# A change to a kernel

A Trainium2 kernel in raw Bass. Each change is traced through the code before it is run; then its result is given, and at the end why.

## The inputs

The reference program's inputs, by name, type and shape:

~~~text
x: float32 [64, 64, 128]
ctx_1024: float32 [64, 64, 128]
g_xattn: float32 [2]
g_ffn: float32 [2]
L0_xattn_Wq: float32 [128, 128]
L0_xattn_Wk: float32 [128, 128]
L0_xattn_Wv: float32 [128, 128]
L0_xattn_Wo: float32 [128, 128]
L0_ffn_ln1_w: float32 [2, 128]
L0_ffn_ln1_b: float32 [2, 128]
L0_ffn_ln2_w: float32 [2, 128]
L0_ffn_ln2_b: float32 [2, 128]
L0_ffn_wq: float32 [2, 128, 128]
L0_ffn_wk: float32 [2, 128, 128]
L0_ffn_wv: float32 [2, 128, 128]
L0_ffn_wo: float32 [2, 128, 128]
L0_ffn_bq: float32 [2, 128]
L0_ffn_bk: float32 [2, 128]
L0_ffn_bv: float32 [2, 128]
L0_ffn_bo: float32 [2, 128]
L0_ffn_gate_w: float32 [2, 128, 8]
L0_ffn_gate_b: float32 [2, 8]
L0_ffn_e_w1: float32 [2, 8, 128, 512]
L0_ffn_e_b1: float32 [2, 8, 512]
L0_ffn_e_w2: float32 [2, 8, 512, 128]
L0_ffn_e_b2: float32 [2, 8, 128]
L1_xattn_Wi_w: float32 [8, 384]
L1_xattn_Wi_b: float32 [8]
L1_xattn_Wf_w: float32 [8, 384]
L1_xattn_Wf_b: float32 [8]
L1_xattn_gn_w: float32 [128]
L1_xattn_gn_b: float32 [128]
L1_ffn_weight_int8: int8 [128, 128]
L1_ffn_weight_scale: float32 [128, 1]
L1_ffn_bias: float32 [128]
~~~

## The kernel

This version passes the check below. Parts that the changes do not touch are left out, as marked.

~~~python
from contextlib import ExitStack
import concourse.bass as bass
from concourse import mybir
P = 128
NSEQ, SEQ, D = 64, 64, 128
TOK = NSEQ * SEQ
NT = TOK // P
SPT = P // SEQ
HEADS, HD = 16, 8
MH, MHD = 8, 16
NE, DFF = 8, 512
CH = DFF // P
BLK = 512
NB = TOK // BLK
SUB = BLK // P
LAYERS = 2
L_SCORES, L_WEIGH, L_OUT = 4, 5, 6
KM_HEADS = 4
ROWGROUPS = HEADS // KM_HEADS
VBUFS = 4
QT = 2
NCH = 4
CHT = NT // NCH
QW = QT * P
TURN = P
NTURN = (2 * TOK + (TURN - 1) * NE) // TURN
YROWS = NTURN * TURN
XBUFS = 4
PIECES = 8
COLS = 2 * NT // PIECES
STRIDE = PIECES // 2
ACT_COLS = 3
HALF_ROW = TOK // 2
ITEMS = 2 * NSEQ
QUAD = 4
QN = QUAD * SEQ
NQUAD = (ITEMS + (QUAD - 1) * NE) // QUAD
PLACES = QUAD * NQUAD
EPS = 1e-5
NEG = -1e30
MAGIC = 12582912.0
GROUP = 2
NGROUP = NT // GROUP
LAND = 3
# ... lines 45 to 50 stand in the diff
TERMS = 3
ROW_M = SEQ
ROW_A = ROW_M + TERMS * SPT
ROWS_IN = 3 * P // 4
SPREADS = TERMS * (SPT + 1)
VCOLS = 48
PAD = 96
DVE_LAST = 4
ROW0_PAIRS = 3.0
F32 = mybir.dt.float32
BF16 = mybir.dt.bfloat16
F16 = mybir.dt.float16
I8 = mybir.dt.int8
U32 = mybir.dt.uint32
I32 = mybir.dt.int32
ALU = mybir.AluOpType
ACT = mybir.ActivationFunctionType
AXX = mybir.AxisListType.X
def seen(eng, sem, value):
    if isinstance(value, int) and value <= 0:
        return
    eng.wait_ge(sem, value)
def capped(value, most):
    return min(value, most) if isinstance(value, int) else value
def arrived(t, par, each):
    return (t - par) * (each // 2) + each
def pipeline(eng, steps, n=NT, unroll=4):
    last = max(step[0] for step in steps)
    head = (last + unroll) // unroll * unroll
    def call(step, t, k):
        step[1](t, k % 2, *(k % buffers for buffers in step[2:]))
    for i in range(head):
        for step in steps:
            if i >= step[0]:
                call(step, i - step[0], i - step[0])
    with eng.Fori(head // unroll, n // unroll, 1) as turn:
        i0 = turn * unroll
        for u in range(unroll):
            for step in steps:
                call(step, i0 + (u - step[0]), u - step[0])
    for i in range(n // unroll * unroll, n + last):
        for step in steps:
# ... lines 93 to 106 left out
def chained(eng, segments, hooks=(), n=NT, unroll=4, opening=8):
# ... lines 108 to 120 left out
    def rolled(seg, begin, end):
        with eng.Fori(begin // unroll, end // unroll, 1) as turn:
            i0 = turn * unroll
# ... lines 124 to 141 left out
def build(nc, A, out):
    with ExitStack() as ctx:
# ... lines 144 to 200 left out
        before = sb("before", [NSEQ, NSEQ])
# ... lines 202 to 221 left out
        ctx_dup = sb("ctx_dup", [P, DUPS, D])
# ... lines 223 to 227 left out
        v17 = sb("v17", [P, DUPS, MH * (MHD + 1) + VCOLS])
# ... lines 229 to 244 left out
        probs = work[:, 2048:4096].rearrange("p (b n) -> p b n", b=2)
# ... lines 246 to 305 left out
        ctil = probs[:, :, 512:1024]
# ... lines 307 to 334 left out
        ps_s3 = ps_s[:, :].rearrange("p (r n) -> p r n", r=2)
        ps_xa3 = ps_xa[:, :].rearrange("p (r n) -> p r n", r=2)
        names = """weights_loaded b2b_loaded ffn_w_loaded pool_const setup_t setup_copied dve_setup
        bn_done stat_link vare_ready rstd_ready xn_ready xt_ready xts_ready ctx_used
        log_ready scores_begun proj_ready v_proj k_ready qk_ready kbd_ready vbd_ready scores_ready max_ready shifted_ready probs_ready
        pt_ready pts_ready yt_ready yts_ready o_ready recip_ready y_ready outp_ready x_updated bias_added
# ... lines 341 to 344 left out
        csum_ps gi_ready lsig_ready gate_step at_ps mt_ps nm_ready a_ready d_ready ctil_ready qcopy_ready col_ready sum_ready cent_ready sqsum_ready gained emd_ready
# ... lines 346 to 348 left out
        S = {n: sem(n) for n in names.split()}
# ... lines 350 to 374 left out
        NORM1 = MLSTM + ACT_GROUPS * SUB
        FIRST, EARLY = NT // 4, 20
        CH_CROSS, CH_CROSS2, CH_EARLY, CH_LATE, CH_PRE0, CH_SELF1 = range(6)
        CH_PRE1, CH_M0, CH_M1, CH_N0, CH_N1 = (CH_SELF1 + NGROUP + k for k in range(5))
        AT_MEANS, AT_ROOT, AT_RSTD = NT - 2, NT - 1, NT
        AT_MEANS2, AT_ROOT2, AT_RSTD2 = NT + 7, NT + 8, NT + 9
        ATT = {"x": 0, 0: NT, 1: 2 * NT, "m": 3 * NT}
# ... lines 382 to 395 left out
        XD = (NB - ACT_GROUPS) * SUB
# ... lines 397 to 440 left out
        def _(sp):
            x3 = x_res[:, :].rearrange("p (t d) -> p t d", d=D)
            def x_load(q):
                a, b = q * (NT // 4), (q + 1) * (NT // 4)
                sp.dma_start(x3[:, a:b, :], x_v[:, a:b, :]).then_inc(x_loaded[q], 16)
            def late_loads(k):
                for dst, src in small_loads[k * LATE_EACH:(k + 1) * LATE_EACH]:
                    sp.dma_start(dst, src).then_inc(S["late_loaded"], 16)
            def ctx_load(base):
                def fn(t, par):
                    seen(sp, S["ctx_used"], base + t - 1)
                    sp.dma_start(ctx_in[:, par, :], ctx_v[bass.ds(t, 1), :, :].rearrange("a p d -> p (a d)")
                                 ).then_inc(ctx_loaded[par], 16)
                return fn
            def dup_load(t, par, slot):
                seen(sp, S["vb16_ready"], t + 1 - DUPS)
                sp.dma_start(ctx_dup[:, slot, :], ctx_v[bass.ds(t, 1), :, :].rearrange("a p d -> p (a d)")
                             ).then_inc(dup_loaded[slot], 16)
            def keep_terms(g):
                for j in range(TERMS):
                    sp.wait_ge(S["gate_step"], SPLIT(g) - 2 * (TERMS - 1 - j))
                    sp.dma_start(am_d[g, :, j, :, :, :].rearrange("p b s n -> p (b s n)"),
                                 terms[:, g, j, :, :].rearrange("p b n -> p (b n)")).then_inc(term_kept[j], 16)
            def spread(g, n):
                sp.wait_ge(filled[g], FILL0 + 32)
                keep_terms(g)
                for j in range(n):
                    sp.wait_ge(term_kept[j], KEPT[j] + 16 * (g + 1))
                    spread_term(sp, g, j, am_spread[g])
            def expert_load(l):
                sp.dma_start(w1[:, :, :], A["L0_ffn_e_w1"][l, :, :, :].rearrange("e d f -> d e f")
                             ).then_inc(S["ffn_w_loaded"], 16)
                sp.dma_start(w2[:, :, :, :], A["L0_ffn_e_w2"][l, :, :, :].rearrange("e (c p) d -> p e c d", p=P)
                             ).then_inc(S["ffn_w_loaded"], 16)
            first_ctx = ctx_load(0)
            x_load(0)
            first_ctx(0, 0)
            first_ctx(1, 1)
            for q in range(1, 4):
                x_load(q)
            for t in range(2, 2 * SUB):
                first_ctx(t, t % 2)
                late_loads(t - 2)
            sp.dma_start(b2b[:, :, :], A["L0_ffn_e_b2"][0:1, :, :].to_broadcast([P, NE, D])
                         ).then_inc(S["b2b_loaded"], 16)
            with sp.Fori(SUB, NT // 2, 1) as turn:
                for u in range(2):
                    first_ctx(turn * 2 + u, u)
            expert_load(0)
            sp.wait_ge(S["xn_ready"], PRE0 + NT)
            sp.dma_start(x_d.rearrange("(t p) d -> p t d", p=P), h_t.rearrange("p (t d) -> p t d", d=D)
                         ).then_inc(S["xa_stored"], 16)
            def turn_store(t, par, slot_):
                sp.wait_ge(S["turn_y"], t + 1)
                sp.dma_start(y_d[bass.ds(t * TURN, TURN), :], ty[:, slot_, :]).then_inc(y_stored[slot_], 16)
            pipeline(sp, [(0, turn_store, XBUFS)], NTURN)
            sp.wait_ge(S["second_done"], NT)
            for half in range(2):
                a, b = half * (NT // 2), (half + 1) * (NT // 2)
                sp.dma_start(ctx_rows[:, a * D:b * D].rearrange("p (a d) -> p a d", d=D),
                             ctx_v[a:b, :, :].rearrange("a p d -> p a d")).then_inc(ctx_loaded[half], 16)
            expert_load(1)
            sp.wait_ge(S["quad_out"], NQUAD)
            def fill_rhs(g):
                sp.dma_start(rhs_all[0:ROWS_IN, g * HALF:(g + 1) * HALF, :],
                             rhs_const[0:ROWS_IN, :, :].rearrange("p h n -> p (h n)").unsqueeze(1)
                             .to_broadcast([ROWS_IN, HALF, MH * SEQ])).then_inc(filled[g], 16)
            def fill_lhs(g):
                sp.dma_start(lhs_all[0:ROWS_IN, g * HALF * P:(g + 1) * HALF * P].rearrange("p (t c) -> p t c", c=P),
                             lhs_const[0:ROWS_IN, :].unsqueeze(1).to_broadcast([ROWS_IN, HALF, P])).then_inc(filled[g], 16)
            fill_rhs(0)
            for t in range(DUPS):
                dup_load(t, t % 2, t)
            sp.wait_ge(S["rows_ps"], NB)
            fill_lhs(0)
# ... lines 516 to 524 stand in the diff
                sp.wait_ge(S["o3_ready"], t + 1)
                sp.dma_start(out_v[bass.ds(t, 1), :, :, :].rearrange("a p v d -> p (a v) d"),
                             x_res[:, bass.ds(t * QW, QW)].rearrange("p (v d) -> p v d", v=QT)
                             ).then_inc(S["out_stored"], 16)
            pipeline(sp, [(0, store)], NT // QT)
            sp.wait_ge(S["out_stored"], 16 * (NT // QT))
        @block.gpsimd
        def _(pool):
            n = [0]
            def fresh(ins):
                n[0] += 1
                ins.then_inc(S["pool_const"], 1)
                pool.wait_ge(S["pool_const"], n[0])
            def select(ap, pattern, base, mult, cmp=ALU.is_ge, fill=0.0):
                fresh(pool.affine_select(out=ap, in_=ap, compare_op=cmp, fill=fill, base=base,
                                         pattern=pattern, channel_multiplier=mult))
            fresh(pool.memset(ident[:, :], 0.0))
            select(ident[:, :], [[-1, P]], 0, 1, ALU.not_equal, 1.0)
            fresh(pool.memset(ones_row[:, :], 1.0))
            fresh(pool.memset(wg_wide[:, :, :], 0.0))
            fresh(pool.memset(gate_wide[:, :], 0.0))
            CONSTS.append(n[0])
            def head_mask(buf, hh, hd, width, rows_):
                for part_no in range(P // rows_):
                    part = buf[part_no * rows_:(part_no + 1) * rows_, :, :]
                    fresh(pool.memset(part, 1.0))
                    select(part, [[-hd, hh], [0, width]], 0, 1)
                    select(part, [[hd, hh], [0, width]], hd - 1, -1)
            fresh(pool.memset(vst[:, :, :, :, :, :], 0.0))
            for half in range(2):
                for b in range(VBUFS):
                    fresh(pool.memset(vst[half * 64:(half + 1) * 64, b, :, :, half, HD:HD + 1], 1.0))
            CONSTS.append(n[0])
            head_mask(kmask, KM_HEADS, HD, SEQ, KM_HEADS * HD)
            def routing_constants():
                fresh(pool.memset(ident_pad[:, :], 0.0))
                select(identb[:, :], [[-1, P]], 0, 1, ALU.not_equal, 1.0)
                fresh(pool.memset(causal[:, :, :], 0.0))
                for half in range(2):
                    part = causal[half * 64:(half + 1) * 64, :, :]
                    select(part, [[0, 8], [-1, SEQ]], 0, 1, ALU.is_ge, NEG)
# ... lines 566 to 645 left out
            def kbd_after_scores(t, par):
                pool.wait_ge(S["scores_ready"], ATT[1] + t)
                kbd_step(ATT[1])(t, par)
# ... lines 649 to 661 left out
            chained(pool, [[(2, kbd_step(ATT["x"])), None], [(2, kbd_step(ATT[0])), (4, inner_step)]])
# ... lines 663 to 688 left out
            def operands(t, par, slot):
                pool.wait_ge(dup_loaded[slot], (t - slot) * (16 // DUPS) + DUP0 + 16)
                seen(pool, S["o_ready"], ATT["m"] + t + 1 - DUPS)
                seen(pool, S["scores_ready"], ATT["m"] + t - 1)
# ... lines 693 to 705 left out
            pipeline(pool, [(0, operands, DUPS), (6, gain)])
# ... lines 707 to 721 left out
        def _(act):
# ... lines 723 to 742 left out
            def evac_t(base, l, vk, both):
                def fn(t, par):
                    act.wait_ge(S["xt_ready"], TB[base] + t + 1)
                    seen(act, S["v_proj"], ATT[base] + t)
# ... lines 747 to 753 left out
            def evac_qk(base, l):
                def fn(t, par):
                    act.wait_ge(S["proj_ready"], ATT[base] + t + 1)
                    if l is None and isinstance(t, int):
                        take_over(t)
                    seen(act, S["scores_ready"], ATT[base] + t - 1)
# ... lines 760 to 771 left out
            def evac_v(base):
                def fn(t, par, slot):
                    act.wait_ge(S["v_proj"], ATT[base] + t + 1)
# ... lines 775 to 780 left out
            def exp_step(base):
                def fn(t, par):
                    act.wait_ge(S["shifted_ready"], ATT[base] + t + 1)
                    for half in range(2):
                        part = slice(512 * half, 512 * half + 512)
                        nc.scalar.activation(probs[:, par, part], shifted[:, par, part], ACT.Exp, scale=HD ** -0.5
                                             ).then_inc(S["probs_ready"], 1)
                return fn
            def evac_pt(base, half):
                def fn(t, par):
                    act.wait_ge(S["pt_ready"], 2 * ATT[base] + 2 * t + 1 + half)
                    nc.scalar.copy(probs_t[:, par, 512 * half:512 * half + 512], ps_v[:, :]).then_inc(S["pts_ready"], 1)
                return fn
            def evac_yt(base):
                def fn(t, par):
                    act.wait_ge(S["yt_ready"], ATT[base] + t + 1)
# ... lines 797 to 880 left out
            for g in range(NB):
                seq_affine(g)
                if g + 2 < NB:
                    context_copy(g + 2)
            route_exp(1, NSEQ, 1)
            nc.scalar.preload_act_table_set("gelu_and_others")
            def first_weights(t, par):
                seen(act, S["quad_hid"], t - 1)
                e = act.value_load(expert_of[0:1, bass.ds(t, 1)], min_val=0, max_val=NE - 1)
                nc.scalar.copy(w1s[:, par, :].unsqueeze(1), w1[:, bass.ds(e, 1), :])
                seen(act, S["quad_gelu"], t - 1)
                nc.scalar.copy(b1s[:, par, :], vec_t[:, bass.ds(e * CH + (14 + NE * CH), CH)]
                               ).then_inc(S["w1s_ready"], 1)
            def quad_gelu(t, par):
                act.wait_ge(S["quad_hid"], t + 1)
                seen(act, S["quad_out"], t - 1)
                for c in range(CH):
                    i = nc.scalar.activation(gels[:, par, c * QN:(c + 1) * QN], (ps_s, ps_t)[par][:, c * QN:(c + 1) * QN],
                                             ACT.Gelu, bias=b1s[:, par, c:c + 1])
                i.then_inc(S["quad_gelu"], 1)
            act.wait_ge(S["ffn_w_loaded"], 16 * 4)
            act.wait_ge(S["tables_ready"], 1)
            pipeline(act, [(2, quad_gelu), (0, first_weights)], NQUAD, 2)
            nc.scalar.preload_act_table_set("natural_log_exp_and_others")
            def m_norm(g):
                for t in range(g * SUB, (g + 1) * SUB):
                    nc.scalar.activation(tile(work, t), tile(x_res, t), ACT.Identity, bias=nbias[:, t:t + 1],
                                         scale=rstd[:, t:t + 1]).then_inc(S["xn_ready"], 1)
            def x_copy(g):
                act.wait_ge(S["xg_tr"], g + 1)
                nc.scalar.copy(h_t[:, g * BLK:(g + 1) * BLK], (ps_x, ps_a)[g % 2][:, :]).then_inc(S["xg_sb"], 1)
            row_root(CH_M0, 0, NT // 2)
            act.wait_ge(S["nbias_ready"], 3)
            m_norm(0)
            m_norm(1)
            def softplus(g):
                part = gtmp[:, g * HALF:(g + 1) * HALF, :]
                act.wait_ge(S["gate_link"], g + 1)
                nc.scalar.activation(part, part, ACT.Exp).then_inc(S["gexp_ready"], 1)
                act.wait_ge(S["gexp_ready"], g + 1)
                nc.scalar.activation(part, part, ACT.Ln, bias=1.0).then_inc(S["gln_ready"], 1)
            x_copy(0)
            m_norm(2)
            row_root(CH_M1, NT // 2, NT)
            for g in range(1, NB - 2):
                x_copy(g)
            softplus(0)
            x_copy(NB - 2)
            x_copy(NB - 1)
            softplus(1)
            act.wait_ge(filled[0], FILL0 + 32)
            act.wait_ge(term_kept[TERMS - 1], KEPT[TERMS - 1] + 16)
            spread_term(nc.scalar, 0, TERMS - 1, act_spread)
            def queries(t, par):
                seen(act, S["scores_ready"], ATT["m"] + t - 1)
                for h in range(2):
                    i = nc.scalar.activation(km16[:, par, :, h, :], h_t[:, bass.ds(t * P, P)].rearrange("p (s k) -> p s k", s=SPT),
                                             ACT.Copy, scale=kmask4[:, h, 0:1])
                i.then_inc(S["kbd_ready"], 1)
            def decay_exp(t, par):
                act.wait_ge(S["a_ready"], t + 1)
                seen(act, S["ctil_ready"], t - 1)
                nc.scalar.activation(probs[:, par, 0:512], ps_t[:, par * 512:(par + 1) * 512], ACT.Exp).then_inc(S["d_ready"], 1)
            def copy_col(t, par):
                act.wait_ge(S["o_ready"], ATT["m"] + t + 1)
                if isinstance(t, int) and t == 1:
                    act.wait_ge(S["mt_ps"], 2)
                    nc.scalar.activation(csum[:, :, :].rearrange("p t h -> p (t h)"), ps_v[:, 2 * P:4 * P], ACT.Exp, scale=-1.0
                                         ).then_inc(S["emd_ready"], 1)
                o = (ps_o, ps_v)[par][:, 0:MH * (MHD + 1)].rearrange("p (h d) -> p h d", h=MH)
                nc.scalar.copy(norm_col[:, bass.ds(t, 1), :].rearrange("p a h -> p (a h)").unsqueeze(2), o[:, :, MHD:MHD + 1]
                               ).then_inc(S["col_ready"], 1)
            def square(t, par):
                act.wait_ge(S["cent_ready"], t + 1)
                seen(act, S["sqsum_ready"], t - 1)
                nc.scalar.activation(squares[:, par, :], tile(h_t, t), ACT.Square).then_inc(S["square_ready"], 1)
            pipeline(act, [(4, copy_col), (1, decay_exp), (5, square), (0, queries)])
            act.wait_ge(S["gve_ready"], 1)
            inverse_root(gtmp[:, :, :], lsig[:, :, :], lsig[:, :, :], scale=1.0 / MHD).then_inc(S["gstd_ready"], 1)
            for q in range(NCHUNK):
                a, b = q * CHUNK, (q + 1) * CHUNK
                act.wait_ge(S["vare_ready"], CH_N0 - NGROUP + q + 1)
                inverse_root(rstd[:, a:b], logs[:, 0, a:b], aggr[:, a:b, 1], bias=eps_col[:, :]).then_inc(S["rstd_ready"], 1)
                act.wait_ge(S["nbias_ready"], 4 + q)
                for t in range(a, b):
                    nc.scalar.activation(tile(inner, t), tile(x_res, t), ACT.Identity, bias=nbias[:, t:t + 1],
                                         scale=rstd[:, t:t + 1]).then_inc(S["xn_ready"], 1)
            def unshift(t, par):
                act.wait_ge(S["qb_ready"], t + 1)
                seen(act, S["q8t_ps"], t - 1)
                nc.scalar.activation(q8[:, par, :], qb[:, par, :], ACT.Identity, bias=magic[:, :]
                                     ).then_inc(S["q8_ready"], 1)
# ... lines 973 to 978 left out
        def _(pe):
# ... lines 980 to 1007 left out
            def ctx_transpose(base):
                def fn(t, par):
                    seen(pe, S["vbd_ready"], ATT[base] + t - 1)
# ... lines 1011 to 1013 left out
            def transposes(base, nbase):
                def fn(t, par):
                    seen(pe, S["vbd_ready"], ATT[base] + t - 1)
# ... lines 1017 to 1019 left out
            def project(base, l):
                w = (lambda k: wx[:, k, :]) if l is None else (lambda k: wself[:, l, k, :])
                def fn(t, par):
                    pe.wait_ge(S["xts_ready"], TB[base] + t + 1)
                    if l is None and isinstance(t, int):
# ... lines 1025 to 1040 left out
            def scores(base, masked):
                def fn(t, par):
                    pe.wait_ge(S["kbd_ready"], ATT[base] + t + 1)
                    seen(pe, S["shifted_ready"], ATT[base] + t)
# ... lines 1045 to 1057 left out
                    i.then_inc(S["scores_ready"], 1)
                return fn
            def transpose_probs(base, half):
                def fn(t, par):
                    pe.wait_ge(S["probs_ready"], 2 * ATT[base] + 2 * t + 1 + half)
                    seen(pe, S["pts_ready"], 2 * ATT[base] + 2 * t + half)
                    for q in range(HEADS // 4):
                        j = HEADS // 4 * half + q
                        i = nc.tensor.transpose(ps_v[:, q * P:(q + 1) * P], probs[:, par, j * P:(j + 1) * P], ident[:, :])
                    i.then_inc(S["pt_ready"], 1)
                return fn
            def weigh(base):
                def fn(t, par, slot):
                    seen(pe, S["x_updated"], UPD[base] + t)
                    for j in range(HEADS // 2):
                        if j == HEADS // 4:
                            pe.wait_ge(S["pts_ready"], 2 * ATT[base] + 2 * t + 2)
# ... lines 1075 to 1078 left out
                    i.then_inc(S["o_ready"], 1)
                return fn
            def transpose_y(base):
                def fn(t, par):
                    pe.wait_ge(S["y_ready"], ATT[base] + t + 1)
                    nc.tensor.transpose(ps_o[:, 2 * P:3 * P], y[:, par, :], ident[:, :]).then_inc(S["yt_ready"], 1)
                return fn
            def out_project(base, l):
                def fn(t, par):
                    pe.wait_ge(S["yts_ready"], ATT[base] + t + 1)
# ... lines 1089 to 1139 left out
            def turn_second(t, par, slot_):
                pe.wait_ge(S["turn_gelu"], t + 1)
                if isinstance(t, int):
# ... lines 1143 to 1182 left out
            pe.wait_ge(S["pts_ready"], 2 * ATT[1] + 2 * NT)
# ... lines 1184 to 1224 left out
            wide = HALF + PAD // 16
            for g in range(2):
                mm(ps_t[:, 512 * g:512 * g + wide * 16].rearrange("p (t n) -> p t n", n=16), ones_row[:, :],
                   rows[:, R_GI:R_GI + 16].unsqueeze(1).to_broadcast([1, wide, 16]), True, False)
            pe.wait_ge(S["quad_added"], NQUAD)
            for b in range(NB):
                seen(pe, S["rows_added"], b - 1)
                for k in range(SUB):
                    c = (b * SUB + k) * P
                    i = nc.tensor.transpose(ps_s3[:, b % 2, k * P:(k + 1) * P], inner[:, c:c + P], ident[:, :])
                i.then_inc(S["rows_ps"], 1)
                context_gates(b)
            def x_group(g):
                if g < ACT_GROUPS:
                    pe.wait_ge(S["xn_ready"], MLSTM + (g + 1) * SUB)
                else:
                    pe.wait_ge(S["xd_ready"], (g + 1 - ACT_GROUPS) * SUB)
                seen(pe, S["xg_sb"], g - 1)
                for q in range(SUB):
                    i = nc.tensor.transpose((ps_x, ps_a)[g % 2][:, q * P:(q + 1) * P], xw8[:, g, q * P:(q + 1) * P],
                                            ident[:, :])
                i.then_inc(S["xg_tr"], 1)
            def x_gates(g):
                pe.wait_ge(S["xg_sb"], g + 1)
                for t in range(g * SUB, (g + 1) * SUB):
                    i = gate_product(t, tile(h_t, t), 0)
                return i
            x_group(0)
            x_group(1)
            def flat(a, g):
                return a[:, g * HALF:(g + 1) * HALF, :].rearrange("p t h -> p (t h)")
            def turn_inputs(g):
                pe.wait_ge(S["gi_ready"], g + 1)
                nc.tensor.transpose(ps_o[:, g * P:(g + 1) * P], flat(gates_i, g), ident[:, :]).then_inc(S["at_ps"], 1)
            def turn_forgets(g):
                pe.wait_ge(S["lsig_ready"], g + 1)
                nc.tensor.transpose(ps_v[:, g * P:(g + 1) * P], flat(lsig, g), ident[:, :]).then_inc(S["csum_ps"], 1)
            def turn_maxes(g):
                pe.wait_ge(S["nm_ready"], g + 1)
                nc.tensor.transpose(ps_v[:, (2 + g) * P:(3 + g) * P], nm_t[:, g, :], ident[:, :]).then_inc(S["mt_ps"], 1)
            for g in range(NB):
                if g == NB - 3:
                    turn_inputs(0)
                if g == NB - 2:
                    turn_forgets(0)
                i = x_gates(g)
                if g == NB // 2 - 1:
                    i.then_inc(S["gates_ps"], 1)
                if g + 2 < NB:
                    x_group(g + 2)
            i.then_inc(S["gates_ps"], 1)
            turn_inputs(1)
            turn_maxes(0)
            keep_streaming(12)
            turn_forgets(1)
            def decay_step(t, par):
                if isinstance(t, int) and t in (0, 7):
                    if t == 0:
                        pe.wait_ge(act_spread, SPREAD_ACT + 16 * (SPT + 1))
                    pe.wait_ge(am_spread[t // 7], STORED[2 + t // 7] + 16 * (SPREADS - (SPT + 1 if t == 0 else 0)))
                seen(pe, S["d_ready"], t - 1)
                mm(ps_t[:, par * 512:(par + 1) * 512], lhs_all[0:ROWS_IN, bass.ds(t * P, P)],
                   rhs_all[0:ROWS_IN, bass.ds(t, 1), :].rearrange("p a n -> p (a n)")).then_inc(S["a_ready"], 1)
            def scores16(t, par):
                pe.wait_ge(S["qcopy_ready"], t + 1)
                pe.wait_ge(S["kbd_ready"], ATT["m"] + t + 1)
                seen(pe, S["ctil_ready"], t - 1)
                pe.sem_inc(S["scores_begun"], 1)
                for s in range(SPT):
                    for r in range(2):
                        h_ = slice(64 * r, 64 * r + 64)
                        i = mm((ps_s3, ps_xa3)[par][64 * s:64 * s + 64, r, 0:4 * SEQ], qts[h_, par, s * SEQ:(s + 1) * SEQ],
                               km16[h_, par, s, :, :].rearrange("p h k -> p (h k)"))
                i.then_inc(S["scores_ready"], 1)
            def weigh16(t, par, slot):
                if isinstance(t, int) and t == 3:
                    pe.wait_ge(S["emd_ready"], 1)
                pe.wait_ge(S["ctil_ready"], t + 1)
                pe.wait_ge(S["vb16_ready"], t + 1)
                seen(pe, S["cent_ready"], t - 1)
                pe.sem_inc(S["scores_begun"], 1)
                if isinstance(t, int) and t == 1:
                    turn_maxes(1)
                for h in range(MH):
                    for s in range(SPT):
                        r = slice(64 * s, 64 * s + 64)
                        a = h * (MHD + 1)
                        i = mm((ps_o, ps_v)[par][r, a:a + VCOLS], ctil[r, par, h * SEQ:(h + 1) * SEQ], v17[r, slot, a:a + VCOLS])
                i.then_inc(S["o_ready"], 1)
            pipeline(pe, [(3, weigh16, DUPS), (0, decay_step), (1, scores16)], unroll=8)
# ... lines 1315 to 1333 left out
        def _(dve):
# ... lines 1335 to 1362 left out
            def row_rstd(k, a=0, b=NT, twice=False, bias=False):
                c = slice(a, b)
                dve.wait_ge(S["rstd_ready"], k + 1)
                if twice or bias:
                    V.scalar_tensor_tensor(nbias[:, c], mean[:, c], -1.0, rstd[:, c], ALU.mult, ALU.mult
                                           ).then_inc(S["nbias_ready"], 1)
            def row_stats(k, need):
                row_means(k, need)
                row_rstd(k)
# ... lines 1372 to 1376 left out
            def norm_step(src, base, tb, scale):
                def fn(t, par):
                    if isinstance(t, int):
# ... lines 1380 to 1383 left out
            def max_step(base):
                def fn(t, par):
                    dve.wait_ge(S["scores_ready"], ATT[base] + t + 1)
# ... lines 1387 to 1389 left out
            def shift_step(base):
                def fn(t, par):
                    dve.wait_ge(S["max_ready"], ATT[base] + t + 1)
# ... lines 1393 to 1397 left out
            def y_step(base):
                def fn(t, par):
                    dve.wait_ge(S["o_ready"], ATT[base] + t + 1)
                    o3_ = ps_o[:, 0:HEADS * (HD + 1)].rearrange("p (h d) -> p h d", h=HEADS)
                    V.reciprocal(recip[:, par, :].unsqueeze(2), o3_[:, :, HD:HD + 1]).then_inc(S["recip_ready"], 1)
                    dve.wait_ge(S["recip_ready"], ATT[base] + t + 1)
# ... lines 1404 to 1407 left out
            def add_step(base, dst, scale):
                def fn(t, par):
                    dve.wait_ge(S["outp_ready"], ATT[base] + t + 1)
# ... lines 1411 to 1548 left out
            def turn_weights(t, par, slot_):
                if isinstance(t, int):
# ... lines 1551 to 1582 left out
            row_rstd(CH_CROSS, 0, FIRST)
# ... lines 1584 to 1589 left out
            chained(dve, [attention("x", x_res, x_res, CROSS, rstd, coef[:, 0:1]),
                          attention(0, x_res, inner, SELF0, rstd_twice, 1.0)],
                    {1: lambda: x_sums(FIRST, FIRST + 6), 2: lambda: x_sums(FIRST + 6, FIRST + 12),
                     3: lambda: x_sums(FIRST + 12, FIRST + 18), 4: lambda: x_sums(FIRST + 18, NT),
                     5: lambda: row_means(CH_CROSS2, NT, FIRST, NT), 7: lambda: row_rstd(CH_CROSS2, FIRST, NT),
                     9: small_weights,
                     AT_MEANS: lambda: row_means(CH_EARLY, NT + EARLY, 0, EARLY, True),
                     AT_RSTD: lambda: row_rstd(CH_EARLY, 0, EARLY, True),
                     AT_MEANS2: lambda: row_means(CH_LATE, 2 * NT, EARLY, NT, True),
                     AT_RSTD2: lambda: row_rstd(CH_LATE, EARLY, NT, True)})
# ... lines 1600 to 1678 left out
                dve.wait_ge(S["hs_ready"], 2)
                for q in range(1, 4):
                    residual(q)
                dve.wait_ge(S["place_link"], k[0])
                dve.wait_ge(S["place_ps"], 3)
                link(V.tensor_copy(inner[:, :].rearrange("p (q i) -> p q i", i=SEQ),
                                   ps_x[:, 2 * PLACES:2 * PLACES + NSEQ].unsqueeze(2).to_broadcast([P, NSEQ, SEQ])))
                dve.wait_ge(S["tables_ready"], 1)
            make_tables()
            def add_quad(t, par):
                q = [dve.value_load(col_of[0:1, bass.ds(QUAD * t + g, 1)], min_val=0, max_val=TOK + QN - SEQ)
                     for g in range(QUAD)]
                dve.wait_ge(S["quad_out"], t + 1)
                seen(dve, S["quad_added"], t)
                for g in range(QUAD):
                    i = V.scalar_tensor_tensor(inner_all[:, bass.ds(q[g], SEQ)], (ps_o, ps_v)[par][:, g * SEQ:(g + 1) * SEQ],
                                               place_w[:, bass.ds(QUAD * t + g, 1)], inner_all[:, bass.ds(q[g], SEQ)],
                                               ALU.mult, ALU.add)
                i.then_inc(S["quad_added"], 1)
            pipeline(dve, [(0, add_quad)], NQUAD, 2)
            dve.wait_ge(S["quad_added"], NQUAD)
            def add_rows(b):
                dve.wait_ge(S["rows_ps"], b + 1)
                c = slice(b * BLK, (b + 1) * BLK)
                V.scalar_tensor_tensor(x_res[:, c], ps_s3[:, b % 2, :], tg[:, 2:3], x_res[:, c], ALU.mult, ALU.add
                                       ).then_inc(S["rows_added"], 1)
            def block_sums(b):
                dve.wait_ge(S["rows_added"], b + 1)
                for t in range(b * SUB, (b + 1) * SUB):
                    V.bn_stats(stats[:, t, :], tile(x_res, t)).then_inc(S["bn_done"], 1)
            def m_norm(g):
                for t in range(g * SUB, (g + 1) * SUB):
                    V.tensor_scalar(tile(work, t), tile(x_res, t), mean[:, t:t + 1], rstd[:, t:t + 1],
                                    ALU.subtract, ALU.mult).then_inc(S["xd_ready"], 1)
            def m_bias(g):
                if g < ACT_GROUPS:
                    dve.wait_ge(S["xn_ready"], MLSTM + (g + 1) * SUB)
                else:
                    dve.wait_ge(S["xd_ready"], (g + 1 - ACT_GROUPS) * SUB)
                xg3 = x_res[:, g * BLK:(g + 1) * BLK].rearrange("p (t d) -> p t d", d=D)
                V.tensor_tensor(xg3, xg3, rowb[:, R_GNB:R_GNB + D].unsqueeze(1).to_broadcast([P, SUB, D]), ALU.add
                                ).then_inc(S["xb_ready"], 1)
            add_rows(0)
            for b in range(1, NB // 2 + 1):
                add_rows(b)
                block_sums(b - 1)
            row_means(CH_M0, 4 * NT + NT // 2, 0, NT // 2)
            add_rows(NB // 2 + 1)
            block_sums(NB // 2)
            row_rstd(CH_M0, 0, NT // 2, False, True)
            for b in range(NB // 2 + 2, NB):
                add_rows(b)
                block_sums(b - 1)
            block_sums(NB - 1)
            row_means(CH_M1, 5 * NT, NT // 2, NT)
            m_norm(ACT_GROUPS)
            row_rstd(CH_M1, NT // 2, NT)
            for g in range(ACT_GROUPS + 1, NB):
                m_norm(g)
            gi, gf = gates_i, gates_f
            steps = [0]
            def gate_step(i):
                steps[0] += 1
                i.then_inc(S["gate_step"], 1)
                dve.wait_ge(S["gate_step"], steps[0])
            def gates_in(g):
                t_ = slice(g * HALF, (g + 1) * HALF)
                dve.wait_ge(S["gates_ps"], g + 1)
                both = ps_t[:, 512 * g:512 * g + HALF * 16].rearrange("p (t k h) -> p t k h", k=2, h=MH)
                V.tensor_copy(gf[:, t_, :], both[:, :, 1, :]).then_inc(S["gates_sb"], 1)
                dve.wait_ge(S["gates_sb"], g + 1)
                V.scalar_tensor_tensor(gtmp[:, t_, :], gf[:, t_, :], -1.0, gf[:, t_, :], ALU.mult, ALU.min
                                       ).then_inc(S["gate_link"], 1)
                V.tensor_copy(gi[:, t_, :], both[:, :, 0, :]).then_inc(S["gi_ready"], 1)
            def log_gates(g):
                t_ = slice(g * HALF, (g + 1) * HALF)
                dve.wait_ge(S["gln_ready"], g + 1)
                V.scalar_tensor_tensor(lsig[:, t_, :], gf[:, t_, :], 0.0, gtmp[:, t_, :], ALU.min, ALU.subtract
                                       ).then_inc(S["lsig_ready"], 1)
            def running(g):
                dve.wait_ge(S["csum_ps"], g + 1)
                gate_step(V.tensor_tensor_scan(cs_t, again[:, 0, :], ps_v[:, g * P:(g + 1) * P], 0.0, ALU.mult, ALU.add))
                dve.wait_ge(S["at_ps"], g + 1)
                gate_step(V.tensor_tensor(am[:, 0, :], ps_o[:, g * P:(g + 1) * P], cs_t, ALU.subtract))
                gate_step(V.tensor_tensor_scan(am[:, 1, :], again[:, 1, :], am[:, 0, :], 0.0, ALU.add, ALU.max))
            def split_terms(g):
                value = am
                for j in range(TERMS):
                    gate_step(V.tensor_copy(terms[:, g, j, :, :], value))
                    if j < TERMS - 1:
                        gate_step(V.tensor_tensor(rest, value, terms[:, g, j, :, :], ALU.subtract))
# ... lines 1770 to 1775 stand in the diff
            log_gates(0)
            m_bias(3)
            running(0)
            gates_in(1)
            split_terms(0)
            stabiliser(0)
            m_bias(4)
# ... lines 1783 to 1799 stand in the diff
                V.tensor_reduce(head_sum[:, par, :], o[:, :, 0:MHD], AXX, ALU.add).then_inc(S["sum_ready"], 1)
                dve.wait_ge(S["sum_ready"], t + 1)
                V.scalar_tensor_tensor(tile(h_t, t).rearrange("p (h d) -> p h d", h=MH),
                                       head_sum[:, par, :].unsqueeze(2).to_broadcast([P, MH, MHD]), -1.0 / MHD,
                                       o[:, :, 0:MHD], ALU.mult, ALU.add).then_inc(S["cent_ready"], 1)
            def square_sum(t, par):
                dve.wait_ge(S["square_ready"], t + 1)
                V.tensor_reduce(lsig[:, bass.ds(t, 1), :].rearrange("p a h -> p (a h)"),
                                squares[:, par, :].rearrange("p (h d) -> p h d", h=MH), AXX, ALU.add
                                ).then_inc(S["sqsum_ready"], 1)
            pipeline(dve, [(2, ctil_step), (4, centre), (6, square_sum)])
            def head_norms():
                k = [0]
                def link(i):
                    k[0] += 1
                    i.then_inc(S["gn_link"], 1)
                    dve.wait_ge(S["gn_link"], k[0])
                def flat(a):
                    return a[:, :, :].rearrange("p t h -> p (t h)")
                dve.wait_ge(S["col_ready"], NT)
                col = flat(norm_col)
                link(V.tensor_scalar(col, col, 0.25, None, ALU.mult))
                link(V.scalar_tensor_tensor(col, col, -1.0, col, ALU.mult, ALU.max))
                dve.wait_ge(S["emd_ready"], 1)
                link(V.tensor_tensor(col, col, flat(csum), ALU.max))
                link(V.tensor_scalar(col, col, 1e-6, 4.0, ALU.add, ALU.mult))
                link(V.tensor_tensor(col, col, col, ALU.mult))
                dve.wait_ge(S["sqsum_ready"], NT)
                V.scalar_tensor_tensor(flat(lsig), col, EPS * MHD, flat(lsig), ALU.mult, ALU.add
                                       ).then_inc(S["gve_ready"], 1)
                dve.wait_ge(S["gstd_ready"], 1)
                w = CHUNK * D
                def apply(q):
                    part = gtmp[:, q * CHUNK:(q + 1) * CHUNK, :].rearrange("p t h -> p (t h)")
                    y3 = h_t[:, q * w:(q + 1) * w].rearrange("p (n d) -> p n d", d=MHD)
                    link(V.tensor_tensor(y3, y3, part.unsqueeze(2).to_broadcast([P, CHUNK * MH, MHD]), ALU.mult))
                    V.tensor_tensor(x_res[:, q * w:(q + 1) * w], x_res[:, q * w:(q + 1) * w], h_t[:, q * w:(q + 1) * w], ALU.add
                                    ).then_inc(S["x_updated"], 1)
                def quarter_means(q):
                    dve.wait_ge(S["bn_done"], 5 * NT + (q + 1) * CHUNK)
                    for t in range(q * CHUNK, (q + 1) * CHUNK):
# ... lines 1841 to 1908 left out
~~~

## The check

Each version is built for the chip and then run in the instruction-level simulator with its race detector on. The run must end, and the outputs must be finite and agree with the reference within bounds. A version can fail by a data race, a semaphore race, a deadlock, NaN or inf, wrong values, a read of memory that it has not written, or a refusal by the build. The simulator fills memory that was never written with NaN and refuses most reads of bytes that still belong to an earlier tile.

## Change 1, to the kernel above

~~~diff
--- before.py
+++ after.py
@@ -45,6 +45,7 @@
 LEAD = GROUP + LAND
 AHEAD = GROUP + 5
 RING = 8
+LATE_BIAS = {3: 6, 6: 7}
 ACT_GROUPS = 3
 HALF = NT // 2
 DUPS = 4
@@ -516,9 +517,13 @@
             fill_lhs(1)
             fill_rhs(1)
             spread(0, TERMS - 1)
+            for u in range(DUPS // 2):
+                dup_load(DUPS + u, u % 2, u)
             sp.wait_ge(act_spread, SPREAD_ACT + 16 * (SPT + 1))
             spread(1, TERMS)
-            with sp.Fori(1, NT // DUPS, 1) as turn:
+            for u in range(DUPS // 2, DUPS):
+                dup_load(DUPS + u, u % 2, u)
+            with sp.Fori(2, NT // DUPS, 1) as turn:
                 for u in range(DUPS):
                     dup_load(turn * DUPS + u, u % 2, u)
             def store(t, par):
@@ -1770,6 +1775,18 @@
                         value = rest
             def stabiliser(g):
                 V.tensor_tensor(nm_t[:, g, :], cs_t, am[:, 1, :], ALU.add).then_inc(S["nm_ready"], 1)
+            def ctil_product(t, par):
+                dve.wait_ge(S["d_ready"], t + 1)
+                dve.wait_ge(S["scores_ready"], ATT["m"] + t + 1)
+                seen(dve, S["o_ready"], ATT["m"] + t - 1)
+                V.tensor_tensor(ctil[:, par, :].rearrange("p (r n) -> p r n", r=2), (ps_s3, ps_xa3)[par][:, :, 0:4 * SEQ],
+                                probs[:, par, 0:512].rearrange("p (r n) -> p r n", r=2), ALU.mult
+                                ).then_inc(S["ctil_ready"], 1)
+            def ctil_step(t, par):
+                if not isinstance(t, int) or t > 1:
+                    ctil_product(t, par)
+                if isinstance(t, int) and t in LATE_BIAS:
+                    m_bias(LATE_BIAS[t])
             gates_in(0)
             for g in range(ACT_GROUPS):
                 m_bias(g)
@@ -1783,17 +1800,10 @@
             log_gates(1)
             m_bias(5)
             running(1)
-            m_bias(6)
+            ctil_product(0, 0)
+            ctil_product(1, 1)
             split_terms(1)
             stabiliser(1)
-            m_bias(7)
-            def ctil_step(t, par):
-                dve.wait_ge(S["d_ready"], t + 1)
-                dve.wait_ge(S["scores_ready"], ATT["m"] + t + 1)
-                seen(dve, S["o_ready"], ATT["m"] + t - 1)
-                V.tensor_tensor(ctil[:, par, :].rearrange("p (r n) -> p r n", r=2), (ps_s3, ps_xa3)[par][:, :, 0:4 * SEQ],
-                                probs[:, par, 0:512].rearrange("p (r n) -> p r n", r=2), ALU.mult
-                                ).then_inc(S["ctil_ready"], 1)
             def centre(t, par):
                 dve.wait_ge(S["col_ready"], t + 1)
                 o = (ps_o, ps_v)[par][:, 0:MH * (MHD + 1)].rearrange("p (h d) -> p h d", h=MH)
~~~

### Trace

1. The diff by hunk.
 - `LATE_BIAS = {3: 6, 6: 7}` is a new host table from ctil step to bias group.
 - On SP, dup loads 4 and 5 move ahead of the `act_spread` wait, 6 and 7 follow `spread(1, TERMS)`, and the loop starts at turn 2. It touches `ctx_dup` and `dup_loaded`.
 - On DVE, `ctil_product` holds the old body. `ctil_step` skips it for integer t of 0 and 1, and calls `m_bias(LATE_BIAS[t])` for integer t in the table.
 - The direct `m_bias(6)` and `m_bias(7)` go. Products 0 and 1 are called between `running(1)` and `split_terms(1)`. It touches `ctil`, `ctil_ready`, `x_res` and `xb_ready`.

2. SP loads. The old loop covered t = 4 to 31. The new code covers 4, 5, then 6, 7, then turns 2 to 7, which are t = 8 to 31. Slots are 0, 1, 2, 3 in order, so each `dup_loaded[slot]` gets the same number of increments.

3. Can the early loads block SP for ever? `seen(sp, S["vb16_ready"], t + 1 - DUPS)` gives 1 and 2 for t = 4 and 5. Pool `operands(0)` and `operands(1)` wait for first loads already issued, for `o_ready` at most ATT["m"]-2, and for `scores_ready` ATT["m"]-1 and ATT["m"]. None of these needs a new-phase score. The body of `operands` is left out, but its printed waits close no cycle. Loads 6 and 7 need counts 3 and 4. `operands(3)` needs scores 0 and 1, which PE issues before needing `am_spread[1]` at t = 7. SP can proceed.

4. Can `ctil_product(0)` be met where it now stands? It needs `d_ready` 1 and `scores_ready` ATT["m"]+1. PE reaches its pipeline after `turn_forgets(1)`, which waits for `lsig_ready` 2, supplied by `log_gates(1)` earlier on DVE. `decay_step(0)` needs the group 0 spreads. Their terms come from `split_terms(0)`, also earlier, and SP issued `spread(0, TERMS - 1)` before the new loads. ACT issues its own term after `softplus(1)`, whose `gate_link` 2 comes from `gates_in(1)`. All are ahead of the product.

5. `ctil_product(1)` needs `d_ready` 2 and ATT["m"]+2 scores. PE trips run decay 0; decay 1, scores 0; decay 2, scores 1. `decay_step(2)` wants `d_ready` 1, and `scores16(1)` wants no product. ACT runs `decay_exp(1)` with `seen` at 0. The two products do not need `split_terms(1)`.

6. Does starting weigh16 early overwrite group 1 gate data? `weigh16(0)` writes `ps_o` columns 0 to 166 (a = 119 plus 48), overlapping the 128 to 255 read by `running(1)`. `weigh16(1)` does the same in `ps_v`. Both reads passed through `gate_step`, which waits for completion before DVE issues the products, and PE waits for `ctil_ready`. Ordered. `turn_maxes(1)` inside `weigh16(1)` waits for `nm_ready` 2; DVE reaches `stabiliser(1)` without waiting on it, so this closes too.

7. Operands of the product are the former ones: one PSUM input, one SBUF input, SBUF output. Legality is unchanged. `ctil_ready` reaches 2 before the pipeline, and t = 2 waits for `o_ready` ATT["m"]+1. Since steps 0 and 1 skip the product, the total remains 32.

8. Do both late biases really get traced? The call is `pipeline(dve, [(2, ctil_step), (4, centre), (6, square_sum)])`, with unroll 4 and n = 32. So `last` = 6 and `head = (6 + 4) // 4 * 4` = 8. Head trips i = 0 to 7 pass t = i - 2, which are the integers 0 to 5. At i = 5, t = 3, an integer in the table, so `m_bias(6)` is emitted.

9. t = 6 belongs to i = 8. That is the first copy of the `Fori(2, 8, 1)` body, where t is `i0 + (u - step[0])` with `i0 = turn * unroll`, a loop value. `isinstance(t, int)` is false there, so the table is not consulted. The product for t = 6 does run through the first condition. Middle trips, such as turn 4, behave likewise. The tail is i = 32 to 37, with integer t of 30 and 31, neither in the table. Therefore `m_bias(7)` is never emitted.

10. Consequences. `m_bias` is the printed adder of `rowb[:, R_GNB:...]` to `x_res` columns 3584 to 4095, tiles 28 to 31. Those columns lose that bias before the last `apply`. It also makes the eighth increment of `xb_ready`: calls 0 to 5 and 6 give 7, not NB = 8. No printed line waits on `xb_ready`; the part following `quarter_means` is left out. The semaphore has no other visible purpose than to guard completed biases before `x_res` is updated, and the kernel guards same-engine accesses this way: `m_bias` waits for `xd_ready`, itself raised by DVE. A guard at the full count would never be met, DVE would stop before the residual update, and ACT and SP would wait behind it.

11. The other late bias, `m_bias(6)`, waits for `xd_ready` (7-3)*4 = 16, already raised by the normalisations. It touches only columns 3072 to 3583 of `x_res`, while centre uses `h_t`. No new conflict is seen in the printed lines.

12. Weighing. The omission of `m_bias(7)` is certain on every schedule. It leaves `xb_ready` one short and four tiles without bias. The exact waiter is unseen. Since the increment exists to be waited on, a hang at the eighth count is the likelier first symptom. If no wait asks for 8, wrong values follow wherever the bias is nonzero. The forecast is a deadlock, with wrong values as the second possibility.

Verdict before the run: it deadlocks (chance of passing: 6 in 100).

### Result

The version deadlocked.

~~~text
DeadlockException: Deadlock detected!
simulate(): machine quiescent with 35 timeline(s) still parked — deadlock:
  core 0 I-13089: parked on SemWait { wait: SyncWait { sync_type: semaphore, id: 242, ant_name: Some("xb_ready"), wait_mode: sem_ge_imm, wait_value: Some(8), wait_reg: None }, receive_overhead_ns: 7 }
  core 0 I-2212: parked on SemWait { wait: SyncWait { sync_type: semaphore, id: 135, ant_name: Some("x_updated"), wait_mode: sem_ge_imm, wait_value: Some(100), wait_reg: None }, receive_overhead_ns: 8 }
  core 0 I-297: parked on SemWait { wait: SyncWait { sync_type: semaphore, id: 241, ant_name: Some("o3_ready"), wait_mode: sem_ge_imm, wait_value: Some(1), wait_reg: None }, receive_overhead_ns: 0 }
[cut]
~~~

## Trying a fix

Steps 9 and 10 found it: `xb_ready` is parked at `wait_value: Some(8)` because key 6 of `LATE_BIAS` meets only a loop value, leaving seven increments. The repair must emit `m_bias(7)` once; the unrolled head offers integer t up to 5, so key 5 keeps it late.

~~~diff
--- before.py
+++ after.py
@@ -46,5 +46,5 @@
 AHEAD = GROUP + 5
 RING = 8
-LATE_BIAS = {3: 6, 6: 7}
+LATE_BIAS = {3: 6, 5: 7}
 ACT_GROUPS = 3
 HALF = NT // 2
~~~

At head trip i = 7, `ctil_step` sees the integer 5 and emits `m_bias(7)` once, so `xb_ready` reaches 8 and tiles 28 to 31 get their bias. Its `xd_ready` wait for 20 is already met, and `centre` writes `h_t`, not `x_res`. The remaining risk is a second fault past the old stopping point, such as a buffer in left-out lines that the early products overwrite. That is unlikely, since the run came as far as the residual update without a race. Chance of passing: 92 in 100.

The patched version passed the check.

The run confirms that all eight increments of `xb_ready` arrive and that the outputs agree with the reference; the patched version was not run on a chip. The patch cures the fault. The only wait it adds is the one inside `m_bias(7)`, for `xd_ready` at 20, which is already met there. It gives up one step of the delay for group 7's bias and keeps the early loads and products. Key 4 would also be an unrolled step by the same arithmetic, but no run tried it.

## Why change 1 failed

The deciding rule comes from the printed code: `isinstance(t, int)` holds only in the trips that Python unrolls, before and after the `Fori`, so work hung on it is built only if its number falls there. Before the change `m_bias(6)` and `m_bias(7)` were direct calls outside the pipeline and depended on no such test. A chip would hang too, since no instruction supplies the eighth increment; the Trainium skill's page on debugging hangs lists unsatisfiable semaphore waits as a usual cause. Not run on a chip.

The trace in hindsight. The forecast was right. Steps 8 and 9 decided it, and step 10 counted the increments correctly. Step 10 guessed that an unseen wait asks for the full count; the message confirms it. Step 3 rested on the left-out body of `operands` and on an unseen raiser of `vb16_ready`; the patched version keeps those early loads and passes. Wrong values from the missing bias, the trace's second possibility, stem from the same omission and were not reached; the patched version emits `m_bias(7)` and does not have it.

To carry over. When one-off work is hung on a pipelined step by an integer trip number, compute the head length and the step's offset to confirm that this number is unrolled, then recount the increments of every semaphore that the work raises.
